# A change to a kernel

A Trainium2 kernel in raw Bass. Each change is traced through the code before it is run; then its result is given, and at the end why.

## The inputs

From the reference program:

~~~python
kernel_name = 'mk_sandwich_d1_jaxref_r4_83e46d'
_drawn_inputs = setup_inputs
def setup_inputs(seed: int=0):
    np.random.seed(seed)
    _w = jnp.asarray
    def _L0_attn_setup():
        import jax, jax.numpy as jnp
        import numpy as np
        D_MODEL = 256
        NUM_HEADS = 16
        HEAD_DIM = D_MODEL // NUM_HEADS
        key = jax.random.key(seed)
        ks = jax.random.split(key, 5)
        B, S = (1, 1024)
        scale = 0.02
        return {'x': jax.random.normal(ks[0], (B, S, D_MODEL), dtype=jnp.float32), 'w_q': jax.random.normal(ks[1], (D_MODEL, D_MODEL), dtype=jnp.float32) * scale, 'w_k': jax.random.normal(ks[2], (D_MODEL, D_MODEL), dtype=jnp.float32) * scale, 'w_v': jax.random.normal(ks[3], (D_MODEL, D_MODEL), dtype=jnp.float32) * scale, 'w_o': jax.random.normal(ks[4], (D_MODEL, D_MODEL), dtype=jnp.float32) * scale}
    _L0_attn_in = _L0_attn_setup()
    def _L0_ffn_setup():
        import jax, jax.numpy as jnp
        import numpy as np
        DIM = 256
        def _reference_tuple_inner(x, W_r, W_k, W_v, mu_r, mu_k):
            B, T, C = x.shape
            x_prev = jnp.concatenate([jnp.zeros((B, 1, C), x.dtype), x[:, :-1, :]], axis=1)
            xr = mu_r * x + (1.0 - mu_r) * x_prev
            xk = mu_k * x + (1.0 - mu_k) * x_prev
            r = jax.nn.sigmoid(jnp.einsum('btc,dc->btd', xr, W_r))
            k = jnp.einsum('btc,dc->btd', xk, W_k)
            k_act = jnp.square(jax.nn.relu(k))
            out = r * jnp.einsum('btc,dc->btd', k_act, W_v)
            new_state = x[:, -1, :]
            return (out, new_state)
        key = jax.random.key(seed)
        ks = jax.random.split(key, 6)
        B, T, C = (8, 512, DIM)
        x = jax.random.normal(ks[0], (B, T, C), dtype=jnp.float32)
        s = 1.0 / np.sqrt(C)
        W_r = jax.random.uniform(ks[1], (C, C), jnp.float32, -s, s)
        W_k = jax.random.uniform(ks[2], (C, C), jnp.float32, -s, s)
        W_v = jax.random.uniform(ks[3], (C, C), jnp.float32, -s, s)
        mu_r = jax.random.uniform(ks[4], (C,), jnp.float32)
        mu_k = jax.random.uniform(ks[5], (C,), jnp.float32)
        return {'x': x, 'W_r': W_r, 'W_k': W_k, 'W_v': W_v, 'mu_r': mu_r, 'mu_k': mu_k}
    _L0_ffn_in = _L0_ffn_setup()
    _d = {'L0_attn_x': _L0_attn_in['x'], 'L0_attn_w_q': _L0_attn_in['w_q'], 'L0_attn_w_k': _L0_attn_in['w_k'], 'L0_attn_w_v': _L0_attn_in['w_v'], 'L0_attn_w_o': _L0_attn_in['w_o'], 'L0_ffn_W_r': _L0_ffn_in['W_r'], 'L0_ffn_W_k': _L0_ffn_in['W_k'], 'L0_ffn_W_v': _L0_ffn_in['W_v'], 'L0_ffn_mu_r': _L0_ffn_in['mu_r'], 'L0_ffn_mu_k': _L0_ffn_in['mu_k']}
    _x0 = _d['L0_attn_x']
    _d['L0_attn_x'] = jax.random.normal(jax.random.fold_in(jax.random.key(seed), 1), (8, 1024, 256), dtype=_x0.dtype)
    del _x0
    return _d
def setup_inputs(seed=0):
    import zlib
    import numpy as np
    out = dict(_drawn_inputs(seed))
    spreads = {}
    factors = {}
    for name, (base, spread) in spreads.items():
        noise = np.random.default_rng([zlib.crc32(name.encode()), seed]).standard_normal(out[name].shape)
        drawn = base * np.exp(spread * noise) if base else spread * noise
        out[name] = jnp.asarray(drawn.astype(out[name].dtype))
    for name, factor in factors.items():
        out[name] = (out[name] * factor).astype(out[name].dtype)
    return out
~~~

## The kernel

This version passes the check below. Parts that the changes do not touch are left out, as marked.

~~~python
from contextlib import ExitStack
import itertools
import concourse.bass as bass
import numpy as np
from concourse import mybir
F32 = mybir.dt.float32
F32R = mybir.dt.float32r
I32 = mybir.dt.int32
ALU = mybir.AluOpType
ACT = mybir.ActivationFunctionType
AX = mybir.AxisListType
B, S, D, H = 8, 1024, 256, 16
# ... lines 13 to 18 left out
ROWS, SHIFT = 50, 48
W_NAMES = ("wq", "wk", "wv", "wo", "wkf", "wvf", "wr")
UNITS = 2 * B
STEPS = 32 * UNITS
# ... lines 23 to 37 left out
SPREAD_AT = (12, 18, 26)
FIRST_SPREADS = {1: [(1, (0,), (0,))], 2: [(1, (1,), (0,))], 5: [(1, (1,), (1,))], 6: [(2, (0,), (0,))], 7: [(2, (1,), (0,))],
                 9: [(2, (1,), (1,))], 10: [(3, (0, 1), (0,))], 11: [(3, (1,), (1,))],
                 16: [(qd, (0,), (1,)) for qd in range(4)]}
# ... lines 42 to 56 left out
def plan():
    halves = [[None, None] for _ in range(STEPS)]
# ... lines 59 to 71 left out
    for i, (u, word) in begins.items():
# ... lines 73 to 77 left out
        for row, steps in ((0, at), (1, then)):
            for part, j in enumerate(steps):
                halves[j][row] = ((word, batch), 2 if len(steps) < 2 else part)
# ... lines 81 to 84 left out
    for i in range(STEPS):
        end = []
        if halves[i][1] and halves[i][1][1]:
            end.append((halves[i][1][0], 0))
# ... lines 89 to 94 left out
    return halves, turns, ends, rests
# ... lines 96 to 153 left out
    for word, before in (("k00", "y0"), ("k10", "y1"), ("r0", "z00"), ("v0", "z01"), ("r1", "z10"), ("v1", "z11")):
# ... lines 155 to 176 left out
    def wait_ge(self, *names):
        highest = {}
        for name in names:
            sem, value = self.events.of(name)
            if sem is not None and value > highest.get(sem.name, (None, 0))[1]:
                highest[sem.name] = sem, value
        for key, (sem, value) in highest.items():
            if value > self.passed.get(key, 0):
                self.passed[key] = value
                self.engine.wait_ge(sem, value)
def sandwich_kernel(nc, x, wpack, consts, out):
    with ExitStack() as ctx:
# ... lines 189 to 209 left out
        T = [sb(f"T{i}", [128, 512]) for i in range(2)]
# ... lines 211 to 245 left out
        heads = [(b, qd, hf, kt) for b in range(B) for hf in range(2) for qd in range(4) for kt in range(8)]
# ... lines 247 to 250 left out
        def place(w):
            n = W_NAMES.index(w)
# ... lines 253 to 273 left out
        def weights_here(w):
            return "weights_in", W_NAMES.index(w) // 2
        def part_of(piece):
            def buffer(p):
                return "QK".index(p[0][0]) if p[1] else SENT.index(p[0]) % 3
            mine = [p for p in pieces if p[0][0] in "QK" and buffer(p) == buffer(piece)]
            at = mine.index(piece)
            return buffer(piece), mine[at - 1] if at else None
        def in_quad(b, qd, i, n):
            if b == qd == 0 and not (i == 0 and n == 1):
                return [("direct", i, p, n) for p in range(2)]
            return [("in_quad", b, qd, i, n)]
        def whole_of(w, c, cols=slice(0, 256)):
            at = 512 * (W_NAMES.index(w) - 3) + 256 * c
# ... lines 288 to 293 left out
        def rows_of(a):
            return slice(64 * a, 64 * a + 64) if a < 2 else slice(0, 128)
        def in_order(kind, terms):
            return sorted(terms, key=lambda one: one[1][kind in "DE"])
        def moving_of(word, n):
            kind, at = word[0], [int(d) for d in word[1:]]
            name = dict(Q="wq", K="wk", V="wv", y="wo", k="wkf", r="wr", v="wvf").get(kind)
            w = None if name is None else W_NAMES.index(name)
            src = dict(Q=xnT, K=xnT, V=xnT, D=xnT, E=xnT, y=cT, k=C, r=Bf, v=C)[kind]
            terms = list(itertools.product(range(2), TERMS))
            def operand(j, c, cols, rows):
                if src is xnT:
                    return src[j][rows, c, cols]
                return src[j][rows, c * 512 + cols.start:c * 512 + cols.stop]
            at_first = kind in "DE" or (word, n) == ("Q00", 0)
            def of(rows):
                if kind in "QKkDE":
                    mt = at[0]
                    cols = slice(0, 512) if kind == "k" else slice(at[1] * 512, at[1] * 512 + 512)
                    for k, (c, (i, j)) in enumerate(in_order(kind, terms) if at_first else terms):
                        if kind in "DE":
                            t = "DE".index(kind)
                            still = Bf[i][rows, 512 * t + 256 * c + 128 * mt:512 * t + 256 * c + 128 * mt + 128]
                        else:
                            still = (WH, WL)[i][rows, w, c, mt * 128:mt * 128 + 128]
                        yield slice(0, 512), still, operand(j, c, cols, rows), k == 0, k == 5
                else:
                    for k, (t, (c, (i, j))) in enumerate(itertools.product(range(2), terms)):
                        tokens = slice((2 * at[0] + t) * 128, (2 * at[0] + t) * 128 + 128)
                        yield (slice(t * 256, t * 256 + 256), operand(i, c, tokens, rows), (WH, WL)[j][rows, w, c, :],
                               k == 0, k % 6 == 5)
            return of
        def tensor(e):
# ... lines 327 to 363 left out
            def alone(piece):
# ... lines 365 to 372 left out
                terms = in_order(word[0], list(itertools.product(range(2), TERMS)))
# ... lines 374 to 394 left out
            def halves(enough=99.0):
# ... lines 396 to 411 left out
            def maxima(b, qd, hf, i):
# ... lines 413 to 416 left out
                with e.If(flags[0]):
# ... lines 418 to 423 left out
                    wait_all(e, in_quad(b, qd, 0, hf) + in_quad(b, qd, 1, 0) + in_quad(b, qd, 1, 1)
                             + [("rows", 0), ("rows", 1)])
                    for u in range(16):
                        a, pair, qt = u // 8, u // 4 % 2, 4 * hf + u % 4
                        rows = slice(64 * a, 64 * a + SHIFT)
                        if u >= 2:
                            e.wait_ge(top_dve, 19 * n + u - 1)
                        for kh in range(2):
                            ins = e.matmul(PS[u % 2][:, kh, :], QS[qd][rows, pair, qt * 128:qt * 128 + 128],
                                           KS[qd][rows, pair, kh * 512:kh * 512 + 512], start=True, stop=True)
# ... lines 434 to 438 left out
            def score(i, j):
                b, qd, hf, kt = heads[i]
                pair, a = j // 2, j % 2
                p.wait_ge(("rows", 0), ("rows", 1))
                if b == qd == hf == 0:
                    p.wait_ge(("flag",), in_quad(b, qd, 0, hf)[pair], in_quad(b, qd, 1, kt // 4)[pair])
                else:
                    p.wait_ge(*in_quad(b, qd, 0, hf), *in_quad(b, qd, 1, kt // 4))
                if freed[i, j]:
                    p.wait_ge(freed[i, j])
                rows = slice(64 * a, 64 * a + ROWS)
                e.matmul(PM[bank[i, j]], KS[qd][rows, pair, kt * 128:kt * 128 + 128],
                         QS[qd][rows, pair, hf * 512:hf * 512 + 512], start=True, stop=True) \
# ... lines 452 to 459 left out
            def values(i):
                b, qd, hf, kt = heads[i]
# ... lines 462 to 464 left out
                for j in range(4):
                    ins = e.matmul(PO[32 * j:32 * j + 17, :], V[b % 2][:, kt, 4 * qd + j, :], PT[i % 3][:, j, :],
                                   start=(kt == 0), stop=(kt == 7))
                ins.then_inc(*up(pe_wrote, ("values", i)))
            def period(i):
# ... lines 470 to 475 left out
                halves(.1)
# ... lines 477 to 481 left out
                halves(.55)
                if ahead:
# ... lines 484 to 486 left out
                    halves(1.25)
                    for one in ahead[1:3]:
                        score(*one)
                halves()
# ... lines 491 to 497 left out
            def tail_y_begins(g):
                piece, w = (f"y{g}", u), W_NAMES.index("wo")
# ... lines 500 to 502 left out
                for t in range(2):
                    tokens = slice((2 * g + t) * 128, (2 * g + t) * 128 + 128)
# ... lines 505 to 537 left out
            def tail_k(g):
                for mt in range(2):
                    piece = (f"k{g}{mt}", u)
                    p.wait_ge(freed[piece])
                    for c in range(2):
                        p.wait_ge(("xk", u, g, c))
                        e.matmul(PM[bank[piece]][:, 0:256],
                                 whole_of("wkf", c, slice(128 * mt, 128 * mt + 128)), group(mixes, 0, g, c),
                                 start=(c == 0), stop=(c == 1)) \
                            .then_inc(*up(pe_wrote, ("piece" if c else "k_first", piece)))
            def tail_gate(word, g):
# ... lines 549 to 554 left out
                for t in range(2):
                    for c in range(2):
                        rows = group(mixes, 1, g, c, t) if word == "r" else group(acts, 0, g, c, t)
                        m = PM[v_bank(g, t) if word == "v" else bank[piece]]
                        ins = e.matmul(m[:, 256 * t:256 * t + 256], rows, whole_of("wr" if word == "r" else "wvf", c),
# ... lines 560 to 567 left out
            warmed = itertools.count()
# ... lines 569 to 591 left out
            for i in range(PAIRED):
# ... lines 593 to 596 left out
                halves()
# ... lines 598 to 617 left out
        def scalar(e):
# ... lines 619 to 628 left out
            def parted(w):
                n = W_NAMES.index(w)
# ... lines 631 to 633 left out
            def first(word):
# ... lines 635 to 641 left out
                elif word[0] in "DE":
                    pr, n = at
                    dst, cols = (QS, KS)["DE".index(word[0])][0], slice(512 * n, 512 * n + 512)
                    for a in range(2):
                        rows = slice(64 * a, 64 * a + SHIFT)
                        e.activation(dst[rows, pr, cols], m[rows, :], ACT.Copy) \
# ... lines 648 to 669 left out
            def last_outputs(g):
                for h in range(2):
                    x_ = slice(256 * h, 256 * h + 256)
# ... lines 673 to 677 left out
            for i in range(2):
                cols = slice(512 * i, 512 * i + 512)
# ... lines 680 to 748 left out
        def vector(e):
            p = Program(e, events)
            named = itertools.count()
# ... lines 752 to 762 left out
            def ln1_means(b, g):
                cols = slice(4 * g, 4 * g + 4)
# ... lines 765 to 777 left out
            def parted(w):
                n = W_NAMES.index(w)
# ... lines 780 to 787 left out
            def top(b, qd, hf, i):
# ... lines 789 to 818 left out
            def after_T(piece, stage, head=False):
                word, b = piece
                g, c = int(word[1]), int(word[2])
                cols, m = slice(g * 512, g * 512 + 512), PM[bank[piece]]
# ... lines 823 to 835 left out
            def turned_at(piece):
                return TURNS.index(piece)
            def after_QK(piece, stage, head=False):
                (hi, lo), m, before = parts[part_of(piece)[0]], PM[bank[piece]], part_of(piece)[1]
                if not head:
                    p.wait_ge(("piece", piece))
                    if before:
                        p.wait_ge(("stored", before))
                    e.tensor_copy(hi.bitcast(F32R), m[:, :]).then_inc(*note(("hi", piece)))
                lower(lo.bitcast(F32R), m[:, :], hi, ("hi", piece), ("bank", piece), ("lo", piece))
            def after_DE(piece, stage, head=True):
                word, _ = piece
                i, pr, n = "DE".index(word[0]), int(word[1]), int(word[2])
                cols, dst, m = slice(n * 512, n * 512 + 512), (QS, KS)[i][0], PM[bank[piece]]
                if word == "E11":
                    for a in range(2):
                        rows = slice(64 * a, 64 * a + SHIFT)
                        p.wait_ge(("piece", piece))
                        e.tensor_copy(dst[rows, pr, cols], m[rows, :]).then_inc(*note(("hi", piece, a)))
                for a in range(2):
                    rows = slice(64 * a + 32 * i, 64 * a + 32 * i + 16)
                    lower(dst[rows, pr, cols], m[rows, :], dst[rows, pr, cols].bitcast(F32), ("hi", piece, 1),
# ... lines 858 to 866 left out
            def after_quad(piece, stage):
                g = piece[1]
                at, qd, u = T[g % 2], g % 4, g // 4
                odd, m = qd % 2, qd // 2
# ... lines 871 to 882 left out
                elif stage == 2:
                    cols = slice(512 * m, 512 * m + 512)
# ... lines 885 to 891 left out
            def last_quad():
                g = STEPS // 8 - 1
                at = T[g % 2]
                def turned(h):
                    x_ = slice(256 * h, 256 * h + 256)
                    p.wait_ge(("last_On", h), ("T_read", g - 2))
                    e.transpose(at[:, x_], On[:, x_]).then_inc(*note(("last_turned", h)))
                def divided(h):
                    x_, y = slice(256 * h, 256 * h + 256), slice(8 * h, 8 * h + 8)
# ... lines 901 to 916 left out
            def after_y(piece, stage):
                (word, u), g = piece, int(piece[0][1])
                hf, ts = u % 2, slice(2 * g, 2 * g + 2)
# ... lines 920 to 950 left out
            def after_z(piece, stage):
                (word, u), c = piece, int(piece[0][1])
                m = PM[bank[piece]]
                if stage == 0:
                    p.wait_ge(("piece", piece))
                    if u:
                        p.wait_ge(("product", u - 1, 1))
                    else:
                        p.wait_ge(*[("stored", (w, 0)) for w in SENT if SENT.index(w) % 3 == 2][-1:])
                    e.tensor_copy(Z[:, c, 1:513], m[:, :]).then_inc(*note(("bank", piece), ("Z", u, c)))
                    if u % 2 == 0:
                        if u:
                            p.wait_ge(("product", u - 1, 1))
# ... lines 964 to 973 left out
                elif stage < 3:
                    c, both = stage - 1, slice((stage - 1) * 512, stage * 512)
# ... lines 976 to 981 left out
                else:
                    c, both = stage - 3, slice((stage - 3) * 512, (stage - 2) * 512)
# ... lines 984 to 989 left out
            def last_mix(u):
                both = [slice(0, 512), slice(512, 1024)]
# ... lines 992 to 1007 left out
            def after_k(piece, stage):
# ... lines 1009 to 1015 left out
                for t in range(2):
                    r, cols = scratch[(1 + 4 * u + 2 + t) % 3][:, :], slice(512 * t, 512 * t + 512)
# ... lines 1018 to 1027 left out
            def after_v(piece, stage):
                (word, u), g = piece, int(piece[0][1])
                cols = slice(512 * g, 512 * g + 512)
                if stage == 0:
                    sg = Z[:, :, :].rearrange("p a b -> p (a b)")[:, g * 512:g * 512 + 512]
                    p.wait_ge(("piece", piece), ("sig", u, g), ("xk", u, 0), ("xk", u, 1))
                    e.scalar_tensor_tensor(out=A[:, cols], in0=sg, scalar=1.0, in1=PM[bank[piece]][:, :], op0=ALU.add,
                                           op1=ALU.mult).then_inc(*note(("bank", piece), ("product", u, g)))
                    norm_stats("v", u, g, lambda t: At[:, 2 * g + t, :], ("product", u, g))
# ... lines 1037 to 1048 left out
            for i in range(2):
                cols = slice(512 * i, 512 * i + 512)
# ... lines 1051 to 1084 left out
            for i in range(STEPS):
# ... lines 1086 to 1097 left out
                if hf == 1 and s in LN1_AT and b + 2 < B:
                    k = LN1_AT.index(s)
                    (ln1_stats, ln1_norm)[k % 2](b + 2, k // 2)
            u = UNITS - 1
            def tail_stats(what, g, src, *waits):
                ts = slice(2 * g, 2 * g + 2)
# ... lines 1104 to 1108 left out
            def tail_y_added(g):
                piece, ts = (f"y{g}", u), slice(2 * g, 2 * g + 2)
# ... lines 1111 to 1136 left out
            def tail_product(g, t):
                n, to = 2 * g + t, group(acts, 1, g, t)
                p.wait_ge(("piece", (f"v{g}", u)) if t else ("v_first", g), ("sig", u, g))
                e.scalar_tensor_tensor(out=to, in0=gates[:, 512 * g + 256 * t:512 * g + 256 * t + 256], scalar=1.0,
                                       in1=PM[v_bank(g, t)][:, 256 * t:256 * t + 256], op0=ALU.subtract,
                                       op1=ALU.mult).then_inc(*note(("product", u, g, t)))
                p.wait_ge(("product", u, g, t))
# ... lines 1144 to 1178 left out
        def gpsimd(e):
            p = Program(e, events)
            def rsqrt(what, u, g):
                ts = slice(2 * g, 2 * g + 2)
# ... lines 1183 to 1187 left out
            def ln1_rsqrt(b, g):
                cols = slice(4 * g, 4 * g + 4)
# ... lines 1190 to 1192 left out
            def after(piece, stage):
                word, n = piece
                if word == "quad":
                    if stage == 2:
                        u, m = n // 4, n % 4 // 2
                        cols = slice(512 * m, 512 * m + 512)
# ... lines 1199 to 1203 left out
                elif word[0] == "z" and 0 < stage < 3:
                    c = stage - 1
                    cols = slice(512 * c, 512 * c + 512)
# ... lines 1207 to 1214 left out
                elif word[0] == "v" and stage == 0:
                    rsqrt("v", n, int(word[1]))
                elif word[0] == "v":
                    g, hf = int(word[1]), n % 2
                    ts = slice(2 * g, 2 * g + 2)
                    p.wait_ge(("v", n, g, 1))
                    p.wait_ge(("off_taken", n, g))
                    e.tensor_tensor(xB[hf][:, ts, :], xB[hf][:, ts, :], At[:, ts, :], ALU.add) \
                        .then_inc(*up(pool_wrote, ("added", n, g)))
            e.memset(ones[:, :], 1.0).then_inc(*up(pool_wrote, ("ones",)))
            e.memset(half[:, :], -0.5).then_inc(*up(pool_wrote, ("half_set",)))
            for i in range(2):
                e.memset(PT[i][0:2, :, :], 1.0 - i).then_inc(*up(pool_wrote, ("line", i)))
            def lower_part(w):
                n = W_NAMES.index(w)
                hi, lo = (X[:, n, :, :].rearrange("p a b -> p (a b)") for X in (WH, WL))
                p.wait_ge(("parted_hi", w))
                e.tensor_tensor(lo, place(w), hi.bitcast(F32), ALU.subtract).then_inc(*up(pool_wrote, ("parted", w)))
            ln1_rsqrt(0, 0)
            lower_part("wv")
            ln1_rsqrt(0, 1)
            lower_part("wq")
            lower_part("wk")
            for i in range(STEPS):
                u, s = i // 32, i % 32
                b, hf = u // 2, u % 2
                for piece, stage in ENDS[i] + RESTS[i]:
                    after(piece, stage)
                if u == 0 and s in (4, 6):
                    ln1_rsqrt(1, s // 2 - 2)
                if hf == 1 and s in LN1_AT[::2] and b + 2 < B:
                    ln1_rsqrt(b + 2, LN1_AT.index(s) // 2)
            u = UNITS - 1
            def tail_rsqrt(what, g):
                ts = slice(2 * g, 2 * g + 2)
                p.wait_ge((what, "v", u, g))
                e.tensor_tensor(rsh[:, ts], veh[:, ts], half[:, 0:2], ALU.pow).then_inc(*up(pool_wrote, (what, "r", u, g)))
            def off_taken(g):
                for n in (2 * g, 2 * g + 1):
                    p.wait_ge(("xn2", u, g, 1), ("off", u, g))
                    e.tensor_scalar(xB[1][:, n, :], xB[1][:, n, :], gsm[:, n:n + 1], None, ALU.subtract) \
                        .then_inc(*up(pool_wrote, ("off_taken" if n % 2 else "off_first", u, g)))
            p.wait_ge(("whole",))
            e.tensor_scalar(whole[:, 1024:1536], whole[:, 1024:1536], 0.5, None, ALU.mult) \
                .then_inc(*up(pool_wrote, ("halved", "whole")))
            tail_rsqrt("y", 0)
            tail_rsqrt("y", 1)
            tail_rsqrt("xn2", 0)
            tail_rsqrt("xn2", 1)
            off_taken(0)
            off_taken(1)
            for g, t in itertools.product(range(2), range(2)):
                n = 2 * g + t
                p.wait_ge(("v", "v", u, g, t))
                e.tensor_tensor(rsh[:, n:n + 1], veh[:, n:n + 1], half[:, 0:1], ALU.pow) \
                    .then_inc(*up(pool_wrote, ("v", "r", u, g, t)))
        def sync(e):
            p = Program(e, events)
            flags = []
            lately = {0: [], 1: []}
            named = itertools.count()
            def load_xa(b):
                for g in range(0 if b else 1, 2):
                    if b:
                        p.wait_ge(("piece", ("T11", b - 1)))
                    e.dma_start(xA[:, 4 * g:4 * g + 4, :],
                                x[b, g * 512:g * 512 + 512, :].rearrange("(t p) c -> p t c", p=128)) \
                        .then_inc(*up(xa_in[g], ("xA", b, g), by=16))
            def load_xb(u):
                b, hf = u // 2, u % 2
                p.wait_ge(("out", u - 2) if u >= 2 else ("parted", "wvf"))
                e.dma_start(xB[hf][:, :, :], x[b, hf * 512:hf * 512 + 512, :].rearrange("(t p) c -> p t c", p=128)) \
                    .then_inc(*up(xb_in[hf], ("xB", u), by=16))
            def store(piece):
                word, b = piece
                i, mt, n = "QK".index(word[0]), int(word[1]), int(word[2])
                u = part_of(piece)[0]
                for j in range(2):
                    p.wait_ge((("hi", "lo")[j], piece), *(lately[mt] if b else ()))
                    e.dma_start(scr[i, 8 * mt:8 * mt + 8, i ^ j ^ 1, :, n * 512:n * 512 + 512], parts[u][j]) \
                        .then_inc(*up(part_stored[u], *([("stored", piece)] if j else [("stored_hi", piece)]), by=16))
            def spread(b, qd, tensors=(0, 1), halves=(0, 1), counter=None):
                counter = counter or quad_in[qd]
                cols = slice(512 * halves[0], 512 * halves[-1] + 512)
                for i in tensors:
                    dst, runs = ((QS, Q_RUNS), (KS, K_RUNS))[i]
                    for a, (slot, j, n) in itertools.product(range(2), runs):
                        p.wait_ge(*[("stored", (f"{'QK'[i]}{qd // 2}{h}", b)) for h in halves], ("rows", 1))
                        if b:
                            p.wait_ge(("values", 64 * (b - 1) + 32 + 8 * qd + 7))
                        name = next(named)
                        e.dma_start(
                            dst[qd][64 * a + 16 * slot:64 * a + 16 * (slot + n), :, cols].bitcast(F32),
                            scr[i, 4 * qd + a:4 * qd + 4:2, j:j + n, :, cols].rearrange("h j r n -> (j r) h n")) \
                            .then_inc(*up(counter, ("spread", name), by=16))
                up(counter, ("spread_all", name), *[("in_quad", b, qd, i, n) for i in tensors for n in halves], by=0)
                lately[qd // 2] = (lately[qd // 2] + [("spread_all", name)])[-2:]
            def top(qd, hf, i):
                n = i // 8
                if not flags:
                    p.wait_ge(("flag",))
                    flags.append(e.value_load(flag[0:1, 0:1], min_val=0, max_val=1))
                with e.If(flags[0]):
                    e.wait_ge(top_dve, 19 * n + 19)
                    wait_all(e, [("rows", 0), ("rows", 1)])
                    for a, pair, t in itertools.product(range(2), range(2), range(2)):
                        at, row = 64 * a + SHIFT + t, 8 * a + 4 * pair
                        e.dma_start(QS[qd][at:at + 1, pair, 512 * hf:512 * hf + 512].bitcast(F32)
                                    .rearrange("a (q n) -> a q n", n=128), (top_hi, top_lo)[t][row:row + 4, :]).then_inc(top_sp, 16)
            first = list(first_in)
            e.dma_start(xA[:, 0:2, :], x[0, 0:256, :].rearrange("(t p) c -> p t c", p=128)) \
                .then_inc(*up(xa_in[0], ("xA", 0, 0), by=16))
            e.dma_start(ident[:, :], consts[:, 0:128]).then_inc(*up(ident_in, ("ident",), by=16))
            e.dma_start(wide, wpack[:, 3588:4612]).then_inc(*up(wide_in, ("wide_in",), by=16))
            load_xa(0)
            e.dma_start(mask[:, :], consts[:, 128:256]).then_inc(*up(consts_in, ("mask",), by=16))
            e.dma_start(mu[:, :], wpack[:, 3584:3588]).then_inc(*up(consts_in, ("consts",), by=16))
            e.dma_start(xb_flat[0], wpack[:, 1024:2048]).then_inc(*up(weights_in[1], ("weights_in", 1), by=16))
            e.dma_start(xb_flat[1], wpack[:, 2048:3072]).then_inc(*up(weights_in[2], ("weights_in", 2), by=16))
            e.dma_start(T[0][:, :], wpack[:, 3072:3584]).then_inc(*up(weights_in[3], ("weights_in", 3), by=16))
            for qd, i, a in itertools.product(range(4), range(2), range(2)):
                p.wait_ge(("line", 0), ("line", 1))
                e.dma_start((KS, QS)[i][qd][64 * a + SHIFT:64 * a + SHIFT + 2, :, :].bitcast(F32)
                            .rearrange("s p n -> s (p n)"), PT[i][0:2, :, :].rearrange("s j n -> s (j n)")) \
                    .then_inc(*up(rows_in if qd else rows0_in, ("row", qd, i, a), by=16))
            up(rows0_in, ("rows", 0), by=0)
            up(rows_in, ("rows", 1), by=0)
            load_xa(1)
            top(0, 0, 0)
            store(("Q00", 0))
            for i in range(STEPS):
                u, s = i // 32, i % 32
                b, hf = u // 2, u % 2
                if i % 8 == 7 and i + 1 < STEPS:
                    top(heads[i + 1][1], heads[i + 1][2], i + 1)
                if s == 12:
                    load_xb(u)
                for (word, n), stage in ENDS[i]:
                    if word[0] in "QK":
                        store((word, n))
                for (word, n), stage in RESTS[i]:
                    if word == "v1" and stage == 1:
                        p.wait_ge(("added", n, 0), ("added", n, 1))
                        e.dma_start(out[n // 2, n % 2 * 512:n % 2 * 512 + 512, :].rearrange("(t p) c -> p t c", p=128),
                                    xB[n % 2][:, :, :]).then_inc(*up(out_stored[n % 2], ("out", n), by=16))
                if i == STEPS - 16:
                    p.wait_ge(("piece", ("T11", B - 1)))
                    e.dma_start(whole, wpack[:, 1536:3584]).then_inc(*up(whole_in, ("whole",), by=16))
                if u == 0:
                    for work in FIRST_SPREADS.get(s, ()):
                        spread(0, *work, first.pop())
                if b + 2 < B and (hf, s) == (0, 20):
                    load_xa(b + 2)
                if b + 1 < B and hf == 1 and s in SPREAD_AT:
                    spread(b + 1, SPREAD_AT.index(s))
                if b + 1 < B and hf == 1 and s == 31:
                    spread(b + 1, 3)
            u = UNITS - 1
            for n in range(4):
                p.wait_ge(("added", u, n // 2, n % 2))
                e.dma_start(out[B - 1, 512 + n * 128:512 + n * 128 + 128, :], xB[1][:, n, :]) \
                    .then_inc(*up(out_stored[1], ("out", u, n), by=16))
            for w in range(3):
                p.wait_ge(("stored", [q for q in pieces if q[0][0] in "QK" and part_of(q)[0] == w][-1]))
            p.wait_ge(("out", u - 1), ("out", u, 3))
        for engine in (tensor, scalar, vector, gpsimd, sync):
            engine(Blank())
        events.counting, events.values = False, {}
        program = ctx.enter_context(nc.Block())
        program.sync(sync)
        program.gpsimd(gpsimd)
        program.scalar(scalar)
        program.vector(vector)
        program.tensor(tensor)
def kernel(**inputs):
    import numpy as _np
    import concourse.bacc as _bacc
    from concourse import mybir as _mybir
    from concourse.bass_utils import run_bass_kernel_spmd as _run
    def rows(a, order=_np.arange(256)):
        return _np.ascontiguousarray(_np.asarray(a).T[order].reshape(2, 128, 256).transpose(1, 0, 2)).reshape(128, 512)
    names = ["L0_attn_w_q", "L0_attn_w_k", "L0_attn_w_v", "L0_attn_w_o", "L0_ffn_W_k", "L0_ffn_W_v",
             "L0_ffn_W_r"]
    mus = [_np.asarray(inputs[n]).reshape(2, 128).T for n in ("L0_ffn_mu_r", "L0_ffn_mu_k")]
    turned = _np.arange(256).reshape(2, 2, 4, 16).transpose(0, 2, 1, 3).reshape(256)
    packed = [rows(inputs[n], turned) if n == "L0_attn_w_o" else rows(inputs[n]) for n in names]
    p = _np.arange(128)
    heads = (p[:64].reshape(4, 1, 16) + _np.zeros((1, 4, 1), int)).reshape(256)
    wide = [w.reshape(128, 2, 256)[:, :, heads].reshape(128, 512) for w in packed[0:2]]
    wpack = _np.ascontiguousarray(_np.concatenate(packed + mus + wide, axis=1))
    consts = _np.concatenate([(p[:, None] == p[None, :]), (p[:, None] // 16 == p[None, :] // 16)],
                             axis=1).astype(_np.float32)
    arrays = {"x_dram": _np.ascontiguousarray(inputs["L0_attn_x"]), "w_dram": wpack, "c_dram": consts}
    nc = _bacc.Bacc("TRN2", target_bir_lowering=False, num_devices=1, dynamic_dma_scratch_size=256)
    args = [nc.dram_tensor(n, a.shape, _mybir.dt.from_np(a.dtype), kind="ExternalInput").ap()
            for n, a in arrays.items()]
    args.append(nc.dram_tensor("out_dram", (B, S, D), _mybir.dt.float32, kind="ExternalOutput").ap())
    sandwich_kernel(nc, *args)
    r = _run(nc, [arrays], core_ids=[0])
    return _np.asarray(r.results[0]["out_dram"])
~~~

## The check

Each version is built for the chip and then run in the instruction-level simulator with its race detector on. The run must end, and the outputs must be finite and agree with the reference within bounds. A version can fail by a data race, a semaphore race, a deadlock, NaN or inf, wrong values, a read of memory that it has not written, or a refusal by the build. The simulator fills memory that was never written with NaN and refuses most reads of bytes that still belong to an earlier tile. The race detector takes semaphore waits and drains, with what follows from them, as order. Queue order serves between TensorE's matmuls and transposes, except in the row-tile case below; on another engine it does not order a compute instruction's write after an earlier compute instruction's read, whatever the distance. It also counts as data races, when nothing orders them, two engines on one PSUM bank and 32-partition quadrant, reads included; two matmuls from different row tiles of one tiling mode into one bank and quadrant; and two Pool instructions in which different Q7 cores both read or both write the same 16 partitions, the cores being counted from each operand's start partition. A wait on an engine's compute instruction covers its earlier compute instructions. Most reads of SBUF or PSUM bytes last written under another tensor's name are refused, padding included.

## Change 1, to the kernel above

~~~diff
--- before.py
+++ after.py
@@ -1295,11 +1295,11 @@
                         .then_inc(*up(part_stored[u], *([("stored", piece)] if j else [("stored_hi", piece)]), by=16))
             def spread(b, qd, tensors=(0, 1), halves=(0, 1), counter=None):
                 counter = counter or quad_in[qd]
-                cols = slice(512 * halves[0], 512 * halves[-1] + 512)
-                for i in tensors:
+                for h, i in itertools.product(halves, tensors):
+                    cols = slice(512 * h, 512 * h + 512)
                     dst, runs = ((QS, Q_RUNS), (KS, K_RUNS))[i]
                     for a, (slot, j, n) in itertools.product(range(2), runs):
-                        p.wait_ge(*[("stored", (f"{'QK'[i]}{qd // 2}{h}", b)) for h in halves], ("rows", 1))
+                        p.wait_ge(("stored", (f"{'QK'[i]}{qd // 2}{h}", b)), ("rows", 1))
                         if b:
                             p.wait_ge(("values", 64 * (b - 1) + 32 + 8 * qd + 7))
                         name = next(named)
~~~

### Trace

1. The diff has one hunk, inside `spread` on the sync queue.
 - The tensor loop becomes `for h, i in itertools.product(halves, tensors)`, and `cols` is rebuilt per half, 512 wide. It touches the column ranges of `QS[qd]`, `KS[qd]` and `scr`.
 - The wait names one half: `("stored", (f"{'QK'[i]}{qd // 2}{h}", b))`. It touches the `part_stored` semaphores.
 - The number of DMAs per call, and so the increments on `counter` (`quad_in[qd]` or a `first_in` entry), can grow.

2. Which calls change? Every `FIRST_SPREADS` entry has one half, `(0,)` or `(1,)`; for example `10: [(3, (0, 1), (0,))]` has two tensors and one half. With one half the product gives the tensors in the old order, with the same `cols` and wait. Batch 0 is unchanged. Only `spread(b + 1, ...)` with the defaults changes, for batches 1 to 7. Its order becomes Q half 0, K half 0, Q half 1, K half 1.

3. Coverage for batch 1, qd 0. `cols` is 0:512 and then 512:1024, against 0:1024 before. Each DMA writes `dst[qd][64 * a + 16 * slot:64 * a + 16 * (slot + n), :, cols]`, and the union is the old region. The two halves' destinations are disjoint, so the missing order among these DMAs does no harm. A 512-column shape already occurs in batch 0, and the rearrange groups only `(j r)`, which does not involve the column width. A 512-element row adds few descriptors, far from 65,535 per engine.

4. Can a DMA read `scr` before it is written? `store` writes piece `Q{mt}{n}` to heads `8 * mt:8 * mt + 8`, columns `n * 512:n * 512 + 512`, both planes through `i ^ j ^ 1`. `spread` reads heads `4 * qd + a:4 * qd + 4:2`, all within mt = qd // 2. Columns of half h therefore come solely from the piece named in the wait. For qd 3, half 1, these are Q11 and K11. `("stored", piece)` is attached to the second DMA, so its value counts both stores of 16. The narrower wait covers the narrower read.

5. Can the lower `stored` value be met by another piece's increments? For batch 1 and later, `buffer` gives 0 for Q and 1 for K, so Q00 and Q01 share a semaphore. Formerly the highest value was kept for both; now each is waited for separately. In `after_QK`, `p.wait_ge(("stored", before))` precedes the `tensor_copy` that raises `hi`, and `store` waits for `hi`. The next piece's store DMA is thus issued only after all 32 increments of the previous piece. Each threshold has one set of increments that can reach it. The Trainium skill's warning about two in-flight DMAs sharing a semaphore concerns intermediate counts, and this chain excludes that.

6. The counter: do consumers see early completion? Each DMA still does `.then_inc(*up(counter, ("spread", name), by=16))`. `in_quad` is registered by `up(..., by=0)` after the loops, so it takes the total over both halves, whatever the order. The dry run with `Blank()` walks the same loops, so the values are recomputed. The comprehension's `n` and `i` are local to it, and `name` is the last DMA's. The run tables are in omitted lines; two runs each would make 16 DMAs, 256 counts per batch, 1792 over seven. The Trainium skill does not say what a semaphore's ceiling is.

7. Is overwriting `QS`/`KS` still held back? `if b: p.wait_ge(("values", 64 * (b - 1) + 32 + 8 * qd + 7))` stays before each `dma_start`, the first included. For b = 1, qd 0 this is values 39, the last key tile of quad 0 in half 1. For b = 7, qd 3 it is 447. The earlier batch's scores are finished by then, and they waited for the earlier `in_quad`, so increments of successive batches are also separated.

8. Overwriting `scr`: `store` waits for `lately[mt]`, the last two `spread_all` events. One call still appends one event, at the counter's full total. After batch 1 the pair for mt 0 is qd 0 and qd 1, covering all halves.

9. Could the sync queue block in the new order? The calls at s = 12, 18, 26 and 31 need the same four pieces as before. Between their waits stand only more spread DMAs, and no store moved. No circular wait appears.

10. The riskiest new access is the half-0 read of `scr` before half 1 is stored. It is closed by the `stored` wait for half h, backed by `p.wait_ge(("stored", before))`. Batch 0 is identical and later batches move the same bytes in more DMAs. The forecast is a pass, with residual doubt in the omitted event code.

Verdict before the run: it passes the check (chance of passing: 93 in 100).

### Result

The version passed the check. It also gave the right result on a Trainium2 chip.

## Why change 1 passed

A near version failed with a semaphore race:

~~~text
SemaphoreRace: PE (I-13677) waits for semaphore $118 quad_in0 >= 128, which can be met by SP (I-317) (incremented it to 16), SP (I-318) (incremented it to 32), SP (I-319) (incremented it to 48), SP (I-320) (incremented it to 64), SP (I-322) (incremented it to 80), SP (I-323) (incremented it to 96), SP (I-324) (incremented it to 112), SP (I-325) (incremented it to 128) and also by SP (I-327) (incremented it to 144), SP (I-328) (incremented it to 160), SP (I-329) (incremented it to 176), SP (I-330) (incremented it to 192), SP (I-332) (incremented it to 208), SP (I-333) (incremented it to 224), SP (I-334) (incremented it to 240), SP (I-335) (incremented it to 256): on hardware the wait may pass [cut]
~~~

From that version to this one:

~~~diff
--- before.py
+++ after.py
@@ -1296,9 +1296,9 @@
             def spread(b, qd, tensors=(0, 1), halves=(0, 1), counter=None):
                 counter = counter or quad_in[qd]
-                cols = slice(512 * halves[0], 512 * halves[-1] + 512)
-                for i in tensors:
+                for h, i in itertools.product(halves, tensors):
+                    cols = slice(512 * h, 512 * h + 512)
                     dst, runs = ((QS, Q_RUNS), (KS, K_RUNS))[i]
                     for a, (slot, j, n) in itertools.product(range(2), runs):
-                        p.wait_ge(*[("stored", (f"{'QK'[i]}{qd // 2}{h}", b)) for h in halves], ("rows", 1))
+                        p.wait_ge(("stored", (f"{'QK'[i]}{qd // 2}{h}", b)), ("rows", 1))
                         if b:
                             p.wait_ge(("values", 64 * (b - 1) + 32 + 8 * qd + 7))
@@ -1309,5 +1309,5 @@
                             .then_inc(*up(counter, ("spread", name), by=16))
                 up(counter, ("spread_all", name), *[("in_quad", b, qd, i, n) for i in tensors for n in halves], by=0)
-                lately[qd // 2] = (lately[qd // 2] + [("spread_all", name)])[-4:]
+                lately[qd // 2] = (lately[qd // 2] + [("spread_all", name)])[-2:]
             def top(qd, hf, i):
                 n = i // 8
@@ -1367,9 +1367,7 @@
                     load_xa(b + 2)
                 if b + 1 < B and hf == 1 and s in SPREAD_AT:
-                    for n in range(2):
-                        spread(b + 1, SPREAD_AT.index(s), halves=(n,))
+                    spread(b + 1, SPREAD_AT.index(s))
                 if b + 1 < B and hf == 1 and s == 31:
-                    for n in range(2):
-                        spread(b + 1, 3, halves=(n,))
+                    spread(b + 1, 3)
             u = UNITS - 1
             for n in range(4):
~~~

The change holds because a call still publishes once, after both halves. The easiest break was a per-half event on the shared counter. `up(counter, ("spread_all", name), *[("in_quad", b, qd, i, n) for i in tensors for n in halves], by=0)` stands after the loops, so for a default call every `in_quad` name stands at the total over both halves.

The near version called `spread(b + 1, SPREAD_AT.index(s), halves=(n,))` twice. The first call therefore published `in_quad` at an intermediate count while the second call's DMAs were issued on the same `quad_in`. Its message shows this: PE waits for `quad_in0 >= 128`, which SP's first eight DMAs (to 128) can meet and also the next eight (to 256). Likely these are the half-0 and half-1 calls for batch 1, the first user of `quad_in0` in the printed code. In this version that quad's wait is for 256, and only the complete set reaches it.

The rule comes from the message and from the Trainium skill's DMA page: DMAs in flight on one semaphore can fill each other's intermediate count, and only the full count proves that the data landed. The earlier reads of `scr` are safe because each DMA waits for `stored` of its own piece, and `p.wait_ge(("stored", before))` separates successive pieces.

The trace in hindsight. The forecast was right. Step 6 decided it: `in_quad` "takes the total over both halves". Steps 4 and 5 close the new narrower `stored` wait.

Step 6 left the run tables open ("two runs each would make 16 DMAs, 256 counts per batch"). The message fits: sixteen increments of 16 reach 256, eight per half, so 1792 over seven batches stands. The simulator and chip passes settle the doubt about a semaphore ceiling for this count, and the doubt about the omitted event code for this version. Step 6 did not spell out that an intermediate threshold would be the danger, though its total rules one out.

To carry over. When a batch of DMAs on one semaphore is split into parts, check whether any consumer waits for a count that belongs to one part while the next part's DMAs, ordered neither after that wait nor after the increments it counts, can already increment; one event at the total, after all parts, keeps the wait unambiguous. Check too that each part's narrower source wait names the piece that wrote exactly those bytes.
